# DLRM tower: seven one-hot tables instead of eight, a re-interleaved step schedule, padding zeroed in two parts, and a separate landing buffer for the last group's packed units

A Trainium2 kernel in raw Bass, reviewed for correctness before it was run.

## The reference

~~~python
import numpy as np
import jax
import jax.numpy as jnp
def _softmax(x, axis=-1):
    return jax.nn.softmax(x, axis=axis)
def _gelu(x):
    return jax.nn.gelu(x, approximate=True)
def _silu(x):
    return jax.nn.silu(x)
def _sigmoid(x):
    return jax.nn.sigmoid(x)
def _layernorm(x, axis=-1, eps=1e-05):
    m = jnp.mean(x, axis=axis, keepdims=True)
    v = jnp.var(x, axis=axis, keepdims=True)
    return (x - m) / jnp.sqrt(v + eps)
def _scatter_add(tgt, idx, src, axis=0):
    return tgt.at[idx].add(src)
def _segment_sum(src, seg, n):
    return jax.ops.segment_sum(src, seg, n)
kernel_name = 'mk_dlrm_tower_d1_rec_r8_f29b60'
def setup_inputs(seed: int=0):
    np.random.seed(seed)
    _w = jnp.asarray
    def _rec_inputs():
        import jax
        import jax.numpy as jnp
        _tk = jax.random.key(seed)
        ids = jnp.stack([jax.random.randint(jax.random.fold_in(_tk, 200 + f), (2048,), 0, v, jnp.int32) for f, v in enumerate([1000, 125000, 12500, 1250, 12500, 1000, 1250, 1000, 1000, 1000, 12500, 1000, 1250, 1250, 1250, 1000, 1000, 12500, 1250, 1250, 1000, 1000, 1250, 1000, 1250, 12500])], axis=1)
        tbl_0 = 0.05 * jax.random.normal(jax.random.fold_in(_tk, 500 + 0), (1000, 128), jnp.float32)
        tbl_1 = 0.05 * jax.random.normal(jax.random.fold_in(_tk, 500 + 1), (125000, 128), jnp.float32)
        tbl_2 = 0.05 * jax.random.normal(jax.random.fold_in(_tk, 500 + 2), (12500, 128), jnp.float32)
        tbl_3 = 0.05 * jax.random.normal(jax.random.fold_in(_tk, 500 + 3), (1250, 128), jnp.float32)
        tbl_4 = 0.05 * jax.random.normal(jax.random.fold_in(_tk, 500 + 4), (12500, 128), jnp.float32)
        tbl_5 = 0.05 * jax.random.normal(jax.random.fold_in(_tk, 500 + 5), (1000, 128), jnp.float32)
        tbl_6 = 0.05 * jax.random.normal(jax.random.fold_in(_tk, 500 + 6), (1250, 128), jnp.float32)
        tbl_7 = 0.05 * jax.random.normal(jax.random.fold_in(_tk, 500 + 7), (1000, 128), jnp.float32)
        tbl_8 = 0.05 * jax.random.normal(jax.random.fold_in(_tk, 500 + 8), (1000, 128), jnp.float32)
        tbl_9 = 0.05 * jax.random.normal(jax.random.fold_in(_tk, 500 + 9), (1000, 128), jnp.float32)
        tbl_10 = 0.05 * jax.random.normal(jax.random.fold_in(_tk, 500 + 10), (12500, 128), jnp.float32)
        tbl_11 = 0.05 * jax.random.normal(jax.random.fold_in(_tk, 500 + 11), (1000, 128), jnp.float32)
        tbl_12 = 0.05 * jax.random.normal(jax.random.fold_in(_tk, 500 + 12), (1250, 128), jnp.float32)
        tbl_13 = 0.05 * jax.random.normal(jax.random.fold_in(_tk, 500 + 13), (1250, 128), jnp.float32)
        tbl_14 = 0.05 * jax.random.normal(jax.random.fold_in(_tk, 500 + 14), (1250, 128), jnp.float32)
        tbl_15 = 0.05 * jax.random.normal(jax.random.fold_in(_tk, 500 + 15), (1000, 128), jnp.float32)
        tbl_16 = 0.05 * jax.random.normal(jax.random.fold_in(_tk, 500 + 16), (1000, 128), jnp.float32)
        tbl_17 = 0.05 * jax.random.normal(jax.random.fold_in(_tk, 500 + 17), (12500, 128), jnp.float32)
        tbl_18 = 0.05 * jax.random.normal(jax.random.fold_in(_tk, 500 + 18), (1250, 128), jnp.float32)
        tbl_19 = 0.05 * jax.random.normal(jax.random.fold_in(_tk, 500 + 19), (1250, 128), jnp.float32)
        tbl_20 = 0.05 * jax.random.normal(jax.random.fold_in(_tk, 500 + 20), (1000, 128), jnp.float32)
        tbl_21 = 0.05 * jax.random.normal(jax.random.fold_in(_tk, 500 + 21), (1000, 128), jnp.float32)
        tbl_22 = 0.05 * jax.random.normal(jax.random.fold_in(_tk, 500 + 22), (1250, 128), jnp.float32)
        tbl_23 = 0.05 * jax.random.normal(jax.random.fold_in(_tk, 500 + 23), (1000, 128), jnp.float32)
        tbl_24 = 0.05 * jax.random.normal(jax.random.fold_in(_tk, 500 + 24), (1250, 128), jnp.float32)
        tbl_25 = 0.05 * jax.random.normal(jax.random.fold_in(_tk, 500 + 25), (12500, 128), jnp.float32)
        _rk = jax.random.fold_in(_tk, 7)
        r_dense_features = -0.000520686 + 1.00062 * jax.random.normal(jax.random.fold_in(_rk, 101), (2048, 128), jnp.float32)
        W_top1 = 0.0405887 * jax.random.normal(jax.random.fold_in(_tk, 801), (607, 512), jnp.float32)
        W_top2 = 0.0441942 * jax.random.normal(jax.random.fold_in(_tk, 802), (512, 256), jnp.float32)
        W_top3 = 0.0625 * jax.random.normal(jax.random.fold_in(_tk, 803), (256, 1), jnp.float32)
        b_top1 = jnp.zeros((512,), jnp.float32)
        b_top2 = jnp.zeros((256,), jnp.float32)
        return (r_dense_features, ids, tbl_0, tbl_1, tbl_2, tbl_3, tbl_4, tbl_5, tbl_6, tbl_7, tbl_8, tbl_9, tbl_10, tbl_11, tbl_12, tbl_13, tbl_14, tbl_15, tbl_16, tbl_17, tbl_18, tbl_19, tbl_20, tbl_21, tbl_22, tbl_23, tbl_24, tbl_25, W_top1, b_top1, W_top2, b_top2, W_top3)
    r_dense_features, ids, tbl_0, tbl_1, tbl_2, tbl_3, tbl_4, tbl_5, tbl_6, tbl_7, tbl_8, tbl_9, tbl_10, tbl_11, tbl_12, tbl_13, tbl_14, tbl_15, tbl_16, tbl_17, tbl_18, tbl_19, tbl_20, tbl_21, tbl_22, tbl_23, tbl_24, tbl_25, W_top1, b_top1, W_top2, b_top2, W_top3 = _rec_inputs()
    def _L0_rec_setup():
        import jax, jax.numpy as jnp
        import numpy as np
        F = 26
        N = F + 1
        _TRIU_I, _TRIU_J = np.triu_indices(N, k=1)
        key = jax.random.key(seed)
        k1, k2 = jax.random.split(key)
        B, D = (2048, 128)
        dense_features = jax.random.normal(k1, (B, D), dtype=jnp.float32)
        sparse_features = jax.random.normal(k2, (B, F, D), dtype=jnp.float32)
        return {'dense_features': dense_features, 'sparse_features': sparse_features}
    _L0_rec_all = _L0_rec_setup()
    _L0_rec_in = {k: v for k, v in _L0_rec_all.items() if k in ()}
    del _L0_rec_all
    return {'r_dense_features': r_dense_features, 'ids': ids, 'tbl_0': tbl_0, 'tbl_1': tbl_1, 'tbl_2': tbl_2, 'tbl_3': tbl_3, 'tbl_4': tbl_4, 'tbl_5': tbl_5, 'tbl_6': tbl_6, 'tbl_7': tbl_7, 'tbl_8': tbl_8, 'tbl_9': tbl_9, 'tbl_10': tbl_10, 'tbl_11': tbl_11, 'tbl_12': tbl_12, 'tbl_13': tbl_13, 'tbl_14': tbl_14, 'tbl_15': tbl_15, 'tbl_16': tbl_16, 'tbl_17': tbl_17, 'tbl_18': tbl_18, 'tbl_19': tbl_19, 'tbl_20': tbl_20, 'tbl_21': tbl_21, 'tbl_22': tbl_22, 'tbl_23': tbl_23, 'tbl_24': tbl_24, 'tbl_25': tbl_25, 'W_top1': W_top1, 'b_top1': b_top1, 'W_top2': W_top2, 'b_top2': b_top2, 'W_top3': W_top3}
def reference(r_dense_features, ids, tbl_0, tbl_1, tbl_2, tbl_3, tbl_4, tbl_5, tbl_6, tbl_7, tbl_8, tbl_9, tbl_10, tbl_11, tbl_12, tbl_13, tbl_14, tbl_15, tbl_16, tbl_17, tbl_18, tbl_19, tbl_20, tbl_21, tbl_22, tbl_23, tbl_24, tbl_25, W_top1, b_top1, W_top2, b_top2, W_top3):
    import jax
    import jax.numpy as jnp
    def _L0_rec_ref(dense_features, sparse_features):
        import jax, jax.numpy as jnp
        import numpy as np
        F = 26
        N = F + 1
        _TRIU_I, _TRIU_J = np.triu_indices(N, k=1)
        combined = jnp.concatenate([dense_features[:, None, :], sparse_features], axis=1)
        interactions = jnp.einsum('bnd,bmd->bnm', combined, combined)
        interactions_flat = interactions[:, _TRIU_I, _TRIU_J]
        return jnp.concatenate([dense_features, interactions_flat], axis=1)
    e = jnp.stack([tbl_0[ids[:, 0]], tbl_1[ids[:, 1]], tbl_2[ids[:, 2]], tbl_3[ids[:, 3]], tbl_4[ids[:, 4]], tbl_5[ids[:, 5]], tbl_6[ids[:, 6]], tbl_7[ids[:, 7]], tbl_8[ids[:, 8]], tbl_9[ids[:, 9]], tbl_10[ids[:, 10]], tbl_11[ids[:, 11]], tbl_12[ids[:, 12]], tbl_13[ids[:, 13]], tbl_14[ids[:, 14]], tbl_15[ids[:, 15]], tbl_16[ids[:, 16]], tbl_17[ids[:, 17]], tbl_18[ids[:, 18]], tbl_19[ids[:, 19]], tbl_20[ids[:, 20]], tbl_21[ids[:, 21]], tbl_22[ids[:, 22]], tbl_23[ids[:, 23]], tbl_24[ids[:, 24]], tbl_25[ids[:, 25]]], axis=1)
    z = _L0_rec_ref(r_dense_features, e)
    z = z.reshape(z.shape[0], -1)
    h = jnp.concatenate([z, r_dense_features], axis=1)
    h = jnp.maximum(h @ W_top1 + b_top1, 0.0)
    h = jnp.maximum(h @ W_top2 + b_top2, 0.0)
    y = h @ W_top3
    return y
_drawn_inputs = setup_inputs
def setup_inputs(seed=0):
    import zlib
    import numpy as np
    out = dict(_drawn_inputs(seed))
    spreads = {'b_top1': (0.0, 0.1), 'b_top2': (0.0, 0.1)}
    factors = {}
    for name, (base, spread) in spreads.items():
        noise = np.random.default_rng([zlib.crc32(name.encode()), seed]).standard_normal(out[name].shape)
        drawn = base * np.exp(spread * noise) if base else spread * noise
        out[name] = jnp.asarray(drawn.astype(out[name].dtype))
    for name, factor in factors.items():
        out[name] = (out[name] * factor).astype(out[name].dtype)
    return out
~~~

## The kernel before

This version passed the check below.

~~~python
from contextlib import ExitStack
import numpy as np
import concourse.bass as bass
from concourse import mybir
F32 = mybir.dt.float32
F32R = mybir.dt.float32r
F16 = mybir.dt.float16
I32 = mybir.dt.int32
ALU = mybir.AluOpType
ACT = mybir.ActivationFunctionType
P = 128
TABLES = 26
N = TABLES + 1
B = 2048
HOT_ROWS = 1000
HOT = 8
ROWS = [1000, 125000, 12500, 1250, 12500, 1000, 1250, 1000, 1000, 1000, 12500, 1000, 1250, 1250, 1250, 1000, 1000,
        12500, 1250, 1250, 1000, 1000, 1250, 1000, 1250, 12500]
HOT_TABLES = [f for f in range(TABLES) if ROWS[f] == HOT_ROWS][:HOT]
GATHERED_TABLES = [f for f in range(TABLES) if f not in HOT_TABLES]
GATHERED = len(GATHERED_TABLES)
FEATURES = [0] + [1 + f for f in GATHERED_TABLES + HOT_TABLES]
HOT_FEATURE = 1 + GATHERED
HOT_P = 125
HOT_STEPS = HOT_ROWS // HOT_P
HALF_STEPS = HOT_STEPS // 2
LOOKUPS = 2 * HOT
TILE_COUNT = B // P
GROUP = 256
GROUPS = B // GROUP
TILES = GROUP // P
SLOTS = 2 * TILES
HALF = N // 2
UNITS = HALF + 1
CHUNKS = 3
UNIT_P = UNITS * N // CHUNKS
H1, H2 = 512, 256
H1_CHUNKS, H2_CHUNKS = H1 // P, H2 // P
BLOCK = 4
BLOCK_COLS = BLOCK * N
TILE_BLOCKS = P // BLOCK
GROUP_BLOCKS = GROUP // BLOCK
BANK_BLOCKS = 512 // BLOCK_COLS
ROUND_BLOCKS = BANK_BLOCKS
TILE_ROUNDS = TILE_BLOCKS // ROUND_BLOCKS
ROUNDS = TILES * TILE_ROUNDS
PER_BANK = 4
TILE_BANKS = -(-HOT_FEATURE // PER_BANK)
TRANSPOSE_USES = TILES * TILE_BANKS
MLP_USES = H1_CHUNKS + H2_CHUNKS + 1
STEPS = [
    "B0 G0 Q0 G1 H0 G2 H1 Q1 H2 G3 H3 Q2 G4 H4 S0 Q3 W0 G5 H5 W1 M0 G6 W2 M1 G7 M2 Q4 M3 H6 M4 M5".split(),
    "G0 M6 H7 G1 Q0 H8 G2 H9 Q1 G3 H10 G4 H11 Q2 G5 H12 W3 Q3 G6 H13 W4 H14 G7 Q4 H15".split(),
]
LAST_STEPS = [
    "G0 G1 G2 G3 G4 G5 G6 G7 S0 M0 M1 M2 M3 Q0 M4 Q1 M5 Q2 M6 Q3 Q4".split(),
    "G0 G1 G2 G3 G4 G5 G6 G7".split(),
]
FIRST_STEPS = "H0 H1 H2 Q0 H3 H4 H5 Q1 H6 H7 H8 Q2 H9 H10 H11 Q3 H12 H13 Q4 H14 H15".split()
WIDE = 32
def dlrm_tower(nc, dense, ids, hot_ids, row_numbers, tables, w1_dense, w1_again, w1_units, b1, w2, b2, w3, identity, late_rows, bounce, y):
    ctx = ExitStack()
    with ctx:
        def sb(name, shape, dtype):
            return ctx.enter_context(nc.sbuf_tensor(name, shape, dtype))
        def ps(name, shape):
            return ctx.enter_context(nc.psum_tensor(name, shape, F32))
        def sem(name):
            return ctx.enter_context(nc.semaphore(name))
        identity_sb = sb("identity_sb", [P, P], F32)
        late_sb = sb("late_sb", [P, HALF], I32)
        w1d_sb = sb("w1d_sb", [P, H1], F32)
        w1u_hi = sb("w1u_hi", [UNIT_P, CHUNKS, H1], F32R)
        w1u_lo = sb("w1u_lo", [UNIT_P, CHUNKS, H1], F32R)
        w2_hi = sb("w2_hi", [P, H1_CHUNKS, H2], F32R)
        w2_lo = sb("w2_lo", [P, H1_CHUNKS, H2], F32R)
        w3_sb = sb("w3_sb", [P, H2_CHUNKS], F32)
        b1_sb = sb("b1_sb", [P, H1_CHUNKS], F32)
        b2_sb = sb("b2_sb", [P, H2_CHUNKS], F32)
        ids_sb = sb("ids_sb", [P, SLOTS, TABLES], I32)
        rows = sb("rows", [P, TILES, HOT_FEATURE, P], F32)
        hot_ids_sb = sb("hot_ids_sb", [P, B], F16)
        selector = sb("selector", [P, HOT], F16)
        row_numbers_sb = sb("row_numbers_sb", [HOT_P, HOT_STEPS], F32)
        table_hi = sb("table_hi", [HOT_P, HOT, HOT_STEPS, P], F32R)
        table_lo = sb("table_lo", [HOT_P, HOT, HOT_STEPS, P], F32R)
        one_hot = sb("one_hot", [HOT_P, 2, HALF_STEPS, GROUP], F32R)
        embed_t = sb("embed_t", [P, SLOTS, P, WIDE], F32)
        units = sb("units", [P, 2, UNITS, GROUP_BLOCKS], F32)
        packed_hi = sb("packed_hi", [UNIT_P, CHUNKS, GROUP], F32R)
        packed_lo = sb("packed_lo", [UNIT_P, CHUNKS, GROUP], F32R)
        hidden1_hi = sb("hidden1_hi", [P, H1_CHUNKS, GROUP], F32R)
        hidden1_lo = sb("hidden1_lo", [P, H1_CHUNKS, GROUP], F32R)
        scratch = sb("scratch", [P, 4, GROUP], F32)
        y_sb = sb("y_sb", [P, TILE_COUNT], F32)
        packed_raw = scratch[0:UNIT_P, 0:CHUNKS, :]
        hidden1_raw = scratch[:, 0:2, :]
        hidden2 = scratch[:, 2:4, :]
        y_rows = scratch[0:TILE_COUNT, 0, 0:P]
        raw_tables = []
        for k in range(HOT):
            place = embed_t[0:HOT_P, TILES:SLOTS].rearrange("p t b f -> p (t b f)")
            at = place[:, k * HOT_STEPS * P:(k + 1) * HOT_STEPS * P]
            raw_tables.append(at.rearrange("p (j d) -> p j d", d=P))
        landing = [scratch[:, 0:2, :].rearrange("p c b -> p (c b)"), scratch[:, 2:4, :].rearrange("p c b -> p (c b)"),
                   units[:, 1].rearrange("p k q -> p (k q)")[:, 0:H1]]
        w1a_sb = landing[2]
        transpose_ps = ps("transpose_ps", [P, 2, PER_BANK, P])
        gram_ps = ps("gram_ps", [P, 2, 512])
        hot_ids_ps = ps("hot_ids_ps", [P, 512])
        hot_ps = ps("hot_ps", [P, 512])
        mlp_ps = ps("mlp_ps", [P, 2, 512])
        weights_loaded = sem("weights_loaded")
        pieces_loaded = sem("pieces_loaded")
        const_loaded = sem("const_loaded")
        ids_loaded = [sem(f"ids_loaded{i}") for i in range(SLOTS)]
        gathered = [[sem(f"gathered{i}_{u}") for u in range(TILE_BANKS)] for i in range(TILES)]
        dense_loaded = [sem(f"dense_loaded{i}") for i in range(TILES)]
        raw_loaded = [sem(f"raw_loaded{k}") for k in range(HOT)]
        hi_split = sem("hi_split")
        lo_split = sem("lo_split")
        hot_ids_zeroed = sem("hot_ids_zeroed")
        hot_ids_loaded = sem("hot_ids_loaded")
        selector_ready = sem("selector_ready")
        hot_ids_ready = sem("hot_ids_ready")
        one_hot_ready = sem("one_hot_ready")
        hot_ready = sem("hot_ready")
        hot_copied = sem("hot_copied")
        padding_zeroed = sem("padding_zeroed")
        weights_hi = sem("weights_hi")
        weights_lo = sem("weights_lo")
        w1_summed = sem("w1_summed")
        gathers_begun = sem("gathers_begun")
        rounds_begun = sem("rounds_begun")
        transposed = sem("transposed")
        embed_copied = sem("embed_copied")
        gram_ready = sem("gram_ready")
        late_copied = sem("late_copied")
        early_copied = sem("early_copied")
        units_stored = sem("units_stored")
        units_packed = sem("units_packed")
        units_hi = sem("units_hi")
        units_lo = sem("units_lo")
        hidden1_split = sem("hidden1_split")
        mlp_ready = sem("mlp_ready")
        mlp_copied = sem("mlp_copied")
        y_stored = sem("y_stored")
        pieces = [(landing[c][0:UNIT_P], w1u_hi[:, c, :], w1u_lo[:, c, :]) for c in range(CHUNKS)]
        pieces.append((scratch[:, :, :], w2_hi[:, :, :], w2_lo[:, :, :]))
        def features(u):
            return range(PER_BANK * u, min(HOT_FEATURE, PER_BANK * (u + 1)))
        def gathers(u):
            return [f for f in features(u) if f > 0]
        def gram_slot(i):
            return gram_ps[:, i % 2, 0:BANK_BLOCKS * BLOCK_COLS].rearrange("p (q s m) -> p q s m", s=BLOCK, m=N)
        def unit_slot(buf, s, r, first, last):
            at = units[32 * s:32 * s + 32, buf, first:last, r * ROUND_BLOCKS:(r + 1) * ROUND_BLOCKS]
            return at.rearrange("p k q -> p q k")
        block = ctx.enter_context(nc.Block())
        @block.sync
        def _(sp):
            def load_ids(t, slot):
                sp.dma_start(ids_sb[:, slot, :], ids[bass.ds(t * P, P), :]).then_inc(ids_loaded[slot], 16)
            def load_dense(t, t2):
                sp.dma_start(rows[:, t2, 0, :], dense[bass.ds(t * P, P), :]).then_inc(dense_loaded[t2], 16)
            def load_hot_table(k):
                sp.dma_start(raw_tables[k], tables[HOT_TABLES[k]].rearrange("(p j) d -> p j d", p=HOT_P)).then_inc(
                    raw_loaded[k], 16)
            def pack(g, buf):
                sp.wait_ge(early_copied, ROUNDS * (g + 1))
                for s in range(BLOCK):
                    sp.dma_start(bounce.rearrange("(n k) (s q) -> s n k q", n=N, s=BLOCK)[s],
                                 units[32 * s:32 * s + N, buf, :, :]).then_inc(units_stored, 16)
                sp.wait_ge(units_stored, 16 * BLOCK * (g + 1))
                sp.dma_start(packed_raw, bounce.rearrange("(p c) b -> p c b", c=CHUNKS)).then_inc(units_packed, 16)
            def group(g, buf, loads=(True, True)):
                for t2 in range(TILES):
                    if loads[0]:
                        sp.wait_ge(transposed, TRANSPOSE_USES * g + TILE_BANKS * (t2 + 1))
                        load_dense(TILES * (g + 1) + t2, t2)
                    if loads[1]:
                        load_ids(TILES * (g + 2) + t2, buf * TILES + t2)
                pack(g, buf)
            load_ids(0, 0)
            sp.dma_start(identity_sb[:, :], identity).then_inc(const_loaded, 16)
            sp.dma_start(row_numbers_sb[:, :], row_numbers).then_inc(const_loaded, 16)
            load_hot_table(0)
            load_hot_table(1)
            for slot in range(1, SLOTS):
                load_ids(slot, slot)
            for t2 in range(TILES):
                load_dense(t2, t2)
            sp.dma_start(late_sb[:, :], late_rows).then_inc(const_loaded, 16)
            for k in range(2, HOT):
                load_hot_table(k)
            for c in range(CHUNKS):
                sp.dma_start(pieces[c][0], w1_units.rearrange("(p c) h -> c p h", c=CHUNKS)[c]).then_inc(pieces_loaded, 16)
            sp.dma_start(w1d_sb[:, :], w1_dense).then_inc(weights_loaded, 16)
            sp.dma_start(b1_sb[:, :], b1).then_inc(weights_loaded, 16)
            sp.dma_start(b2_sb[:, :], b2).then_inc(weights_loaded, 16)
            sp.dma_start(w3_sb[:, :], w3).then_inc(weights_loaded, 16)
            sp.wait_ge(weights_lo, CHUNKS)
            sp.dma_start(scratch[:, :, :], w2.rearrange("(c p) h -> p c h", p=P)).then_inc(weights_loaded, 16)
            sp.dma_start(w1a_sb, w1_again).then_inc(weights_loaded, 16)
            with sp.Fori(0, GROUPS // 2 - 1) as i:
                group(2 * i, 0)
                group(2 * i + 1, 1)
            group(GROUPS - 2, 0, loads=(True, False))
            group(GROUPS - 1, 1, loads=(False, False))
            sp.wait_ge(mlp_copied, MLP_USES * GROUPS + 2)
            sp.dma_start(y.rearrange("(t p) c -> t (p c)", p=P), y_rows).then_inc(y_stored, 16)
            sp.wait_ge(y_stored, 16)
        @block.gpsimd
        def _(pool):
            def gather(i, slot, first):
                t2 = slot % TILES
                pool.wait_ge(ids_loaded[slot], 16 * (i + 1))
                if not first:
                    pool.sem_inc(gathers_begun, 1)
                for u in range(TILE_BANKS):
                    if not first:
                        pool.wait_ge(transposed, TILE_BANKS * (SLOTS * i + slot - TILES) + u + 1)
                        pool.sem_inc(gathers_begun, 1)
                    for f in gathers(u):
                        table = GATHERED_TABLES[f - 1]
                        nc.gpsimd.indirect_dma_start(
                            rows[:, t2, f, :], None, tables[table],
                            bass.IndirectOffsetOnAxis(ids_sb[:, slot, table:table + 1], 0)).then_inc(gathered[t2][u], 16)
            pool.wait_ge(hot_ids_zeroed, 1)
            nc.gpsimd.dma_start(hot_ids_sb[0:HOT, :], hot_ids).then_inc(hot_ids_loaded, 16)
            for slot in range(SLOTS):
                gather(0, slot, slot < TILES)
            with pool.Fori(1, TILE_COUNT // SLOTS) as i:
                for slot in range(SLOTS):
                    gather(i, slot, False)
        def next_tile(g, buf, t2):
            return (g, buf, 1) if t2 == 0 else (g + 1, 1 - buf, 0)
        @block.scalar
        def _(act):
            def embed_copy(g, buf, t2, u):
                use = t2 * TILE_BANKS + u
                act.wait_ge(transposed, TRANSPOSE_USES * g + use + 1)
                f = features(u)
                out = embed_t[:, buf * TILES + t2, :, f[0]:f[-1] + 1].rearrange("p b n -> p n b")
                nc.scalar.copy(out, transpose_ps[:, use % 2, 0:len(f), :]).then_inc(embed_copied, 1)
            def mlp_copy(g, buf, m):
                act.wait_ge(mlp_ready, MLP_USES * g + m + 1)
                src = mlp_ps[:, m % 2, 0:GROUP]
                if m < H1_CHUNKS:
                    if m >= 2:
                        act.wait_ge(hidden1_split, H1_CHUNKS * g + m - 1)
                    nc.scalar.activation(hidden1_raw[:, m % 2, :], src, ACT.Relu, bias=b1_sb[:, m:m + 1])
                    nc.scalar.activation(hidden1_hi[:, m, :], src, ACT.Relu, bias=b1_sb[:, m:m + 1]).then_inc(mlp_copied, 1)
                elif m < H1_CHUNKS + H2_CHUNKS:
                    c = m - H1_CHUNKS
                    nc.scalar.activation(hidden2[:, c, :].rearrange("p (q s) -> p s q", s=BLOCK),
                                         src.rearrange("p (s q) -> p s q", s=BLOCK),
                                         ACT.Relu, bias=b2_sb[:, c:c + 1]).then_inc(mlp_copied, 1)
                else:
                    nc.scalar.copy(y_sb[:, bass.ds(g * TILES, TILES)], src[:, 0:TILES]).then_inc(mlp_copied, 1)
            def units_upper(g):
                act.wait_ge(units_packed, 16 * (g + 1))
                nc.scalar.copy(packed_hi[:, :, :], packed_raw).then_inc(units_hi, 1)
            def late_columns(g, buf, r):
                act.wait_ge(gram_ready, ROUNDS * g + r + 1)
                for s in range(BLOCK):
                    last = nc.scalar.copy(unit_slot(buf, s, r, 0, UNITS), gram_slot(r)[32 * s:32 * s + 32, :, s, HALF:N])
                last.then_inc(late_copied, 1)
            def hot_copy(g, k, buf):
                act.wait_ge(hot_ready, LOOKUPS * g + 2 * (k + 1))
                out = embed_t[:, buf * TILES:(buf + 1) * TILES, :, HOT_FEATURE + k]
                nc.scalar.copy(out, hot_ps[:, 0:GROUP].rearrange("p (t b) -> p t b", t=TILES)).then_inc(hot_copied, 1)
            def group(g, buf, steps, mlp_before=True):
                for t2 in range(TILES):
                    for step, n in [(x[0], int(x[1:])) for x in steps[t2]]:
                        if step == "G":
                            late_columns(g, buf, t2 * TILE_ROUNDS + n)
                        elif step == "Q":
                            embed_copy(*next_tile(g, buf, t2), n)
                        elif step == "H" and n % 2 == 1:
                            hot_copy(g + 1, n // 2, 1 - buf)
                        elif step == "S" and mlp_before:
                            units_upper(g - 1)
                        elif step == "M" and mlp_before:
                            mlp_copy(g - 1, 1 - buf, n)
                        elif step == "W" and not mlp_before and n < len(pieces):
                            weights_upper(n)
            act.sem_inc(mlp_copied, 1)
            def split_hi(k):
                act.wait_ge(raw_loaded[k], 16)
                nc.scalar.copy(table_hi[:, k], raw_tables[k]).then_inc(hi_split, 1)
            def weights_upper(n):
                if n < CHUNKS:
                    act.wait_ge(pieces_loaded, 16 * CHUNKS)
                else:
                    act.wait_ge(weights_loaded, 16 * 6)
                loaded, hi, _ = pieces[n]
                nc.scalar.copy(hi, loaded).then_inc(weights_hi, 1)
            split_hi(0)
            for step, n in [(x[0], int(x[1:])) for x in FIRST_STEPS]:
                if step == "H" and n % 2 == 0 and n // 2 + 1 < HOT:
                    split_hi(n // 2 + 1)
                elif step == "H" and n % 2 == 1:
                    hot_copy(0, n // 2, 0)
                elif step == "Q":
                    embed_copy(0, 0, 0, n)
            group(0, 0, STEPS, False)
            with act.Fori(0, GROUPS // 2 - 1) as i:
                group(2 * i + 1, 1, STEPS)
                group(2 * i + 2, 0, STEPS)
            group(GROUPS - 1, 1, LAST_STEPS)
            units_upper(GROUPS - 1)
            for m in range(MLP_USES):
                mlp_copy(GROUPS - 1, 1, m)
            act.wait_ge(mlp_ready, MLP_USES * GROUPS + 1)
            nc.scalar.copy(y_rows, mlp_ps[0:TILE_COUNT, 1, 0:P]).then_inc(mlp_copied, 1)
        @block.vector
        def _(dve):
            def early_columns(g, buf, r):
                dve.wait_ge(late_copied, ROUNDS * g + r + 1)
                dve.sem_inc(rounds_begun, 1)
                for s in range(BLOCK):
                    rows_taken = late_sb[32 * s:32 * s + 32, None, :].to_broadcast([32, BANK_BLOCKS, HALF])
                    last = nc.vector.copy_predicated(unit_slot(buf, s, r, 1, UNITS), rows_taken,
                                                     gram_slot(r)[32 * s:32 * s + 32, :, s, 0:HALF])
                last.then_inc(early_copied, 1)
            def make_one_hot(g, n, first=False):
                k, half = n // 2, n % 2
                if not first:
                    dve.wait_ge(hot_ready, LOOKUPS * g + n - 1)
                if half == 0:
                    dve.wait_ge(hot_ids_ready, HOT * g + k + 1)
                steps = slice(half * HALF_STEPS, (half + 1) * HALF_STEPS)
                ids_over = hot_ids_ps[0:HOT_P, None, 0:GROUP].to_broadcast([HOT_P, HALF_STEPS, GROUP])
                numbers_over = row_numbers_sb[:, steps, None].to_broadcast([HOT_P, HALF_STEPS, GROUP])
                nc.vector.tensor_tensor(one_hot[:, half], ids_over, numbers_over, ALU.is_equal).then_inc(one_hot_ready, 1)
            def lower(whole, hi, lo):
                return nc.vector.tensor_tensor(lo, whole, hi.bitcast(F32), ALU.subtract)
            def split_lo(k):
                dve.wait_ge(hi_split, k + 1)
                lower(raw_tables[k], table_hi[:, k], table_lo[:, k]).then_inc(lo_split, 1)
            def units_lower(g):
                dve.wait_ge(units_hi, g + 1)
                lower(packed_raw, packed_hi[:, :, :], packed_lo[:, :, :]).then_inc(units_lo, 1)
            def hidden1_lower(g, m):
                dve.wait_ge(mlp_copied, MLP_USES * g + m + 2)
                lower(hidden1_raw[:, m % 2, :], hidden1_hi[:, m, :], hidden1_lo[:, m, :]).then_inc(hidden1_split, 1)
            def group(g, buf, steps, mlp_before=True):
                for t2 in range(TILES):
                    for step, n in [(x[0], int(x[1:])) for x in steps[t2]]:
                        if step == "G":
                            early_columns(g, buf, t2 * TILE_ROUNDS + n)
                        elif step == "B":
                            make_one_hot(g + 1, 0)
                            make_one_hot(g + 1, 1)
                        elif step == "H" and n + 2 < LOOKUPS:
                            make_one_hot(g + 1, n + 2)
                        elif step == "S" and mlp_before:
                            units_lower(g - 1)
                        elif step == "M" and mlp_before and n < H1_CHUNKS:
                            hidden1_lower(g - 1, n)
                        elif step == "W" and not mlp_before and n < len(pieces):
                            dve.wait_ge(weights_hi, n + 1)
                            lower(*pieces[n]).then_inc(weights_lo, 1)
                        elif step == "W" and not mlp_before and n == len(pieces):
                            dve.wait_ge(weights_loaded, 16 * 6)
                            nc.vector.tensor_tensor(w1d_sb[:, :], w1d_sb[:, :], w1a_sb, ALU.add).then_inc(w1_summed, 1)
            nc.vector.memset(hot_ids_sb[:, :], 0.0).then_inc(hot_ids_zeroed, 1)
            dve.wait_ge(const_loaded, 16 * 3)
            nc.vector.tensor_copy(selector[:, :], identity_sb[:, 0:HOT]).then_inc(selector_ready, 1)
            make_one_hot(0, 0, first=True)
            split_lo(0)
            make_one_hot(0, 1, first=True)
            for step, n in [(x[0], int(x[1:])) for x in FIRST_STEPS]:
                if step == "H" and n % 2 == 0 and n // 2 + 1 < HOT:
                    split_lo(n // 2 + 1)
                if step == "H" and n + 2 < LOOKUPS:
                    make_one_hot(0, n + 2)
            dve.wait_ge(lo_split, HOT)
            for slot in range(SLOTS):
                last = nc.vector.memset(embed_t[:, slot, :, N:WIDE], 0.0)
            last.then_inc(padding_zeroed, 1)
            group(0, 0, STEPS, False)
            with dve.Fori(0, GROUPS // 2 - 1) as i:
                group(2 * i + 1, 1, STEPS)
                group(2 * i + 2, 0, STEPS)
            group(GROUPS - 1, 1, LAST_STEPS)
            units_lower(GROUPS - 1)
            for m in range(H1_CHUNKS):
                hidden1_lower(GROUPS - 1, m)
        @block.tensor
        def _(pe):
            def transposes(g, buf, t2, u, first=False):
                use = t2 * TILE_BANKS + u
                if u == 0:
                    pe.wait_ge(dense_loaded[t2], 16 * (g + 1))
                pe.wait_ge(gathered[t2][u], 16 * len(gathers(u)) * (g + 1))
                if not (first and use < 2):
                    pe.wait_ge(embed_copied, TRANSPOSE_USES * g + use - 1)
                for i, f in enumerate(features(u)):
                    last = nc.tensor.transpose(transpose_ps[:, use % 2, i, :], rows[:, t2, f, :], identity_sb[:, :])
                last.then_inc(transposed, 1)
            def broadcast_ids(g, k):
                nc.tensor.matmul(hot_ids_ps[0:HOT_P, 0:GROUP], selector[:, k:k + 1].to_broadcast([P, HOT_P]),
                                 hot_ids_sb[:, bass.ds(g * GROUP, GROUP)],
                                 start=True, stop=True).then_inc(hot_ids_ready, 1)
            def look_up(g, n, first=False):
                k, half = n // 2, n % 2
                pe.wait_ge(one_hot_ready, LOOKUPS * g + n + 1)
                if half == 0 and first:
                    pe.wait_ge(lo_split, k + 1)
                if half == 0 and not (first and k == 0):
                    pe.wait_ge(hot_copied, HOT * g + k)
                for j in range(HALF_STEPS):
                    step = half * HALF_STEPS + j
                    for table in (table_hi, table_lo):
                        last = nc.tensor.matmul(hot_ps[:, 0:GROUP], table[:, k, step, :], one_hot[:, half, j, :],
                                                start=(step == 0 and table is table_hi),
                                                stop=(step == HOT_STEPS - 1 and table is table_lo))
                last.then_inc(hot_ready, 1)
                if half == 0 and k + 1 < HOT:
                    pe.wait_ge(one_hot_ready, LOOKUPS * g + n + 2)
                    broadcast_ids(g, k + 1)
            def gram(g, buf, t2, n, first):
                r = t2 * TILE_ROUNDS + n
                if n == 0:
                    done = (t2 + 1) * TILE_BANKS
                    pe.wait_ge(embed_copied, TRANSPOSE_USES * g + done)
                    pe.wait_ge(hot_copied, HOT * (g + 1))
                if not (first and r < 2):
                    pe.wait_ge(early_copied, ROUNDS * g + r - 1)
                slot = buf * TILES + t2
                for i in range(ROUND_BLOCKS):
                    b = n * ROUND_BLOCKS + i
                    last = nc.tensor.matmul(gram_ps[:, r % 2, i * BLOCK_COLS:(i + 1) * BLOCK_COLS],
                                            embed_t[:, slot, b * BLOCK:(b + 1) * BLOCK, :],
                                            embed_t[:, slot, b * BLOCK:(b + 1) * BLOCK, 0:N],
                                            start=True, stop=True)
                last.then_inc(gram_ready, 1)
            def dense_columns(buf):
                whole = embed_t[:, buf * TILES:(buf + 1) * TILES, :, 0]
                return whole.rearrange("p t (q s) -> p s t q", s=BLOCK)
            def three_products(out, w, x, start, stop):
                nc.tensor.matmul(out, w[0], x[0], start=start, stop=False)
                nc.tensor.matmul(out, w[0], x[1], start=False, stop=False)
                return nc.tensor.matmul(out, w[1], x[0], start=False, stop=stop)
            def mlp(g, buf, m):
                out = mlp_ps[:, m % 2, 0:GROUP]
                need = H1_CHUNKS + H2_CHUNKS if m == H1_CHUNKS + H2_CHUNKS else max(m - 1, 0)
                pe.wait_ge(mlp_copied, MLP_USES * g + need + 1)
                if m < H1_CHUNKS:
                    h = slice(m * P, (m + 1) * P)
                    nc.tensor.matmul(out, w1d_sb[:, h], dense_columns(buf), start=True, stop=False)
                    if m == 0:
                        pe.wait_ge(units_lo, g + 1)
                    for c in range(CHUNKS):
                        last = three_products(out, (w1u_hi[:, c, h], w1u_lo[:, c, h]),
                                              (packed_hi[:, c, :], packed_lo[:, c, :]), False, c == CHUNKS - 1)
                elif m < H1_CHUNKS + H2_CHUNKS:
                    if m == H1_CHUNKS:
                        pe.wait_ge(hidden1_split, H1_CHUNKS * (g + 1))
                    h = slice((m - H1_CHUNKS) * P, (m - H1_CHUNKS + 1) * P)
                    for c in range(H1_CHUNKS):
                        last = three_products(out, (w2_hi[:, c, h], w2_lo[:, c, h]),
                                              (hidden1_hi[:, c, :], hidden1_lo[:, c, :]), c == 0, c == H1_CHUNKS - 1)
                else:
                    for t in range(TILES):
                        for c in range(H2_CHUNKS):
                            last = nc.tensor.matmul(out[:, t:t + 1], hidden2[:, c, t * P:(t + 1) * P], w3_sb[:, c:c + 1],
                                                    start=(c == 0), stop=(c == H2_CHUNKS - 1))
                last.then_inc(mlp_ready, 1)
            def group(g, buf, steps, first=False):
                for t2 in range(TILES):
                    for step, n in [(x[0], int(x[1:])) for x in steps[t2]]:
                        if step == "G":
                            gram(g, buf, t2, n, first)
                        elif step == "Q":
                            transposes(*next_tile(g, buf, t2), n)
                        elif step == "B":
                            broadcast_ids(g + 1, 0)
                        elif step == "H":
                            look_up(g + 1, n)
                        elif step == "M" and not first:
                            mlp(g - 1, 1 - buf, n)
            pe.wait_ge(const_loaded, 16 * 3)
            pe.wait_ge(selector_ready, 1)
            pe.wait_ge(hot_ids_loaded, 16)
            broadcast_ids(0, 0)
            for step, n in [(x[0], int(x[1:])) for x in FIRST_STEPS]:
                if step == "H":
                    look_up(0, n, first=True)
                else:
                    transposes(0, 0, 0, n, first=True)
            pe.wait_ge(padding_zeroed, 1)
            group(0, 0, STEPS, first=True)
            pe.wait_ge(w1_summed, 1)
            pe.wait_ge(weights_loaded, 16 * 6)
            pe.wait_ge(weights_lo, len(pieces))
            with pe.Fori(0, GROUPS // 2 - 1) as i:
                group(2 * i + 1, 1, STEPS)
                group(2 * i + 2, 0, STEPS)
            group(GROUPS - 1, 1, LAST_STEPS)
            for m in range(MLP_USES):
                mlp(GROUPS - 1, 1, m)
            pe.wait_ge(mlp_copied, MLP_USES * GROUPS + 1)
            nc.tensor.transpose(mlp_ps[0:TILE_COUNT, 1, 0:P], y_sb[:, :], identity_sb[:, :]).then_inc(mlp_ready, 1)
def unit_rows():
    def pair(i, j):
        i, j = min(i, j), max(i, j)
        return P + i * N - i * (i + 1) // 2 + (j - i - 1)
    seen, rows = set(), -np.ones((N, UNITS), int)
    for k in range(UNITS):
        for n in range(N):
            m = k - 1 if k and k <= n < k + HALF else HALF + k
            row = pair(FEATURES[n], FEATURES[m]) if n != m else -1
            if row not in seen | {-1}:
                seen.add(row)
                rows[n, k] = row
    assert len(seen) == N * (N - 1) // 2
    return rows.reshape(-1)
def by_partition(x):
    return np.ascontiguousarray(x.reshape(-1, P).T)
def kernel(**inputs):
    import concourse.bacc as bacc
    from concourse.bass_utils import run_bass_kernel_spmd
    a = {name: np.asarray(x) for name, x in inputs.items()}
    pairs = P + N * (N - 1) // 2
    w1 = a["W_top1"]
    where = unit_rows()
    w1_units = np.zeros((UNITS * N, H1), w1.dtype)
    w1_units[where >= 0] = w1[where[where >= 0]]
    late = np.zeros((BLOCK, 32, HALF), np.int32)
    for k in range(1, UNITS):
        late[:, k:k + HALF, k - 1] = 1
    given = {
        "dense": a["r_dense_features"], "ids": a["ids"], "hot_ids": np.ascontiguousarray(a["ids"].T[HOT_TABLES]),
        "row_numbers": np.arange(HOT_ROWS, dtype=np.float32).reshape(HOT_P, HOT_STEPS),
        **{f"table{f}": a[f"tbl_{f}"] for f in range(TABLES)},
        "w1_dense": np.ascontiguousarray(w1[0:P]), "w1_again": np.ascontiguousarray(w1[pairs:]), "w1_units": w1_units,
        "b1": by_partition(a["b_top1"]), "w2": a["W_top2"], "b2": by_partition(a["b_top2"]), "w3": by_partition(a["W_top3"]),
        "identity": np.eye(P, dtype=np.float32), "late_rows": late.reshape(P, HALF),
    }
    nc = bacc.Bacc("TRN2", target_bir_lowering=False, num_devices=1)
    aps = {n: nc.dram_tensor(n, x.shape, mybir.dt.from_np(x.dtype), kind="ExternalInput").ap() for n, x in given.items()}
    y = nc.dram_tensor("y", (B, 1), F32, kind="ExternalOutput").ap()
    bounce = nc.dram_tensor("bounce", (UNITS * N, GROUP), F32, kind="Internal").ap()
    tables = [aps.pop(f"table{f}") for f in range(TABLES)]
    dlrm_tower(nc, tables=tables, bounce=bounce, y=y, **aps)
    result = run_bass_kernel_spmd(nc, [given], core_ids=[0])
    return result.results[0]["y"]
~~~

## The change

The change moves one 1000-row table from the one-hot matmul path to the gather path, which fills the fifth transpose bank and drops two look-ups per group. It re-interleaves the steps of the steady groups around the shorter look-up list. It also shortens the start: padding is zeroed early for slots 0 and 1 and later for slots 2 and 3, and the late-rows load gets its own semaphore. In the last group the gram rounds run first and the previous group's MLP runs after them, so the last pack's DMA round trip overlaps that MLP; its result lands in the idle `rows` buffer because `scratch` is still in use.

~~~diff
--- before.py
+++ after.py
@@ -12,9 +12,9 @@
 TABLES = 26
 N = TABLES + 1
 B = 2048
 HOT_ROWS = 1000
-HOT = 8
+HOT = 7
 ROWS = [1000, 125000, 12500, 1250, 12500, 1000, 1250, 1000, 1000, 1000, 12500, 1000, 1250, 1250, 1250, 1000, 1000,
         12500, 1250, 1250, 1000, 1000, 1250, 1000, 1250, 12500]
 HOT_TABLES = [f for f in range(TABLES) if ROWS[f] == HOT_ROWS][:HOT]
 GATHERED_TABLES = [f for f in range(TABLES) if f not in HOT_TABLES]
@@ -48,16 +48,16 @@
 TILE_BANKS = -(-HOT_FEATURE // PER_BANK)
 TRANSPOSE_USES = TILES * TILE_BANKS
 MLP_USES = H1_CHUNKS + H2_CHUNKS + 1
 STEPS = [
-    "B0 G0 Q0 G1 H0 G2 H1 Q1 H2 G3 H3 Q2 G4 H4 S0 Q3 W0 G5 H5 W1 M0 G6 W2 M1 G7 M2 Q4 M3 H6 M4 M5".split(),
-    "G0 M6 H7 G1 Q0 H8 G2 H9 Q1 G3 H10 G4 H11 Q2 G5 H12 W3 Q3 G6 H13 W4 H14 G7 Q4 H15".split(),
+    "B0 G0 Q0 G1 H0 G2 Q1 H1 G3 Q2 H2 G4 H3 Q3 G5 H4 S0 W0 Q4 G6 H5 M0 W1 G7 M1 H6 W2 M2 M3 H7".split(),
+    "G0 M4 G1 M5 Q0 G2 H8 M6 G3 H9 Q1 G4 H10 W5 Q2 H11 G5 H12 Q3 G6 H13 W3 Q4 G7 W4".split(),
 ]
 LAST_STEPS = [
-    "G0 G1 G2 G3 G4 G5 G6 G7 S0 M0 M1 M2 M3 Q0 M4 Q1 M5 Q2 M6 Q3 Q4".split(),
-    "G0 G1 G2 G3 G4 G5 G6 G7".split(),
+    "G0 Q0 G1 Q1 G2 Q2 G3 Q3 G4 Q4 G5 G6 G7".split(),
+    "G0 G1 G2 G3 G4 G5 G6 G7 S0 M0 M1 M2 M3 M4 M5 M6".split(),
 ]
-FIRST_STEPS = "H0 H1 H2 Q0 H3 H4 H5 Q1 H6 H7 H8 Q2 H9 H10 H11 Q3 H12 H13 Q4 H14 H15".split()
+FIRST_STEPS = "H0 H1 H2 Q0 H3 H4 H5 Q1 H6 H7 H8 Q2 H9 H10 H11 Q3 H12 H13 Q4".split()
 WIDE = 32
 def dlrm_tower(nc, dense, ids, hot_ids, row_numbers, tables, w1_dense, w1_again, w1_units, b1, w2, b2, w3, identity, late_rows, bounce, y):
     ctx = ExitStack()
     with ctx:
@@ -94,8 +94,9 @@
         scratch = sb("scratch", [P, 4, GROUP], F32)
         y_sb = sb("y_sb", [P, TILE_COUNT], F32)
         packed_raw = scratch[0:UNIT_P, 0:CHUNKS, :]
         hidden1_raw = scratch[:, 0:2, :]
+        last_packed_raw = rows[0:UNIT_P, 0, 0:2 * CHUNKS, :].rearrange("p (c x) d -> p c (x d)", c=CHUNKS)
         hidden2 = scratch[:, 2:4, :]
         y_rows = scratch[0:TILE_COUNT, 0, 0:P]
         raw_tables = []
         for k in range(HOT):
@@ -112,8 +113,9 @@
         mlp_ps = ps("mlp_ps", [P, 2, 512])
         weights_loaded = sem("weights_loaded")
         pieces_loaded = sem("pieces_loaded")
         const_loaded = sem("const_loaded")
+        late_loaded = sem("late_loaded")
         ids_loaded = [sem(f"ids_loaded{i}") for i in range(SLOTS)]
         gathered = [[sem(f"gathered{i}_{u}") for u in range(TILE_BANKS)] for i in range(TILES)]
         dense_loaded = [sem(f"dense_loaded{i}") for i in range(TILES)]
         raw_loaded = [sem(f"raw_loaded{k}") for k in range(HOT)]
@@ -165,23 +167,23 @@
                 sp.dma_start(rows[:, t2, 0, :], dense[bass.ds(t * P, P), :]).then_inc(dense_loaded[t2], 16)
             def load_hot_table(k):
                 sp.dma_start(raw_tables[k], tables[HOT_TABLES[k]].rearrange("(p j) d -> p j d", p=HOT_P)).then_inc(
                     raw_loaded[k], 16)
-            def pack(g, buf):
+            def pack(g, buf, landing):
                 sp.wait_ge(early_copied, ROUNDS * (g + 1))
                 for s in range(BLOCK):
                     sp.dma_start(bounce.rearrange("(n k) (s q) -> s n k q", n=N, s=BLOCK)[s],
                                  units[32 * s:32 * s + N, buf, :, :]).then_inc(units_stored, 16)
                 sp.wait_ge(units_stored, 16 * BLOCK * (g + 1))
-                sp.dma_start(packed_raw, bounce.rearrange("(p c) b -> p c b", c=CHUNKS)).then_inc(units_packed, 16)
-            def group(g, buf, loads=(True, True)):
+                sp.dma_start(landing, bounce.rearrange("(p c) b -> p c b", c=CHUNKS)).then_inc(units_packed, 16)
+            def group(g, buf, loads=(True, True), landing=packed_raw):
                 for t2 in range(TILES):
                     if loads[0]:
                         sp.wait_ge(transposed, TRANSPOSE_USES * g + TILE_BANKS * (t2 + 1))
                         load_dense(TILES * (g + 1) + t2, t2)
                     if loads[1]:
                         load_ids(TILES * (g + 2) + t2, buf * TILES + t2)
-                pack(g, buf)
+                pack(g, buf, landing)
             load_ids(0, 0)
             sp.dma_start(identity_sb[:, :], identity).then_inc(const_loaded, 16)
             sp.dma_start(row_numbers_sb[:, :], row_numbers).then_inc(const_loaded, 16)
             load_hot_table(0)
@@ -189,9 +191,9 @@
             for slot in range(1, SLOTS):
                 load_ids(slot, slot)
             for t2 in range(TILES):
                 load_dense(t2, t2)
-            sp.dma_start(late_sb[:, :], late_rows).then_inc(const_loaded, 16)
+            sp.dma_start(late_sb[:, :], late_rows).then_inc(late_loaded, 16)
             for k in range(2, HOT):
                 load_hot_table(k)
             for c in range(CHUNKS):
                 sp.dma_start(pieces[c][0], w1_units.rearrange("(p c) h -> c p h", c=CHUNKS)[c]).then_inc(pieces_loaded, 16)
@@ -205,9 +207,9 @@
             with sp.Fori(0, GROUPS // 2 - 1) as i:
                 group(2 * i, 0)
                 group(2 * i + 1, 1)
             group(GROUPS - 2, 0, loads=(True, False))
-            group(GROUPS - 1, 1, loads=(False, False))
+            group(GROUPS - 1, 1, loads=(False, False), landing=last_packed_raw)
             sp.wait_ge(mlp_copied, MLP_USES * GROUPS + 2)
             sp.dma_start(y.rearrange("(t p) c -> t (p c)", p=P), y_rows).then_inc(y_stored, 16)
             sp.wait_ge(y_stored, 16)
         @block.gpsimd
@@ -257,11 +259,11 @@
                                          src.rearrange("p (s q) -> p s q", s=BLOCK),
                                          ACT.Relu, bias=b2_sb[:, c:c + 1]).then_inc(mlp_copied, 1)
                 else:
                     nc.scalar.copy(y_sb[:, bass.ds(g * TILES, TILES)], src[:, 0:TILES]).then_inc(mlp_copied, 1)
-            def units_upper(g):
+            def units_upper(g, landing=packed_raw):
                 act.wait_ge(units_packed, 16 * (g + 1))
-                nc.scalar.copy(packed_hi[:, :, :], packed_raw).then_inc(units_hi, 1)
+                nc.scalar.copy(packed_hi[:, :, :], landing).then_inc(units_hi, 1)
             def late_columns(g, buf, r):
                 act.wait_ge(gram_ready, ROUNDS * g + r + 1)
                 for s in range(BLOCK):
                     last = nc.scalar.copy(unit_slot(buf, s, r, 0, UNITS), gram_slot(r)[32 * s:32 * s + 32, :, s, HALF:N])
@@ -308,9 +310,9 @@
             with act.Fori(0, GROUPS // 2 - 1) as i:
                 group(2 * i + 1, 1, STEPS)
                 group(2 * i + 2, 0, STEPS)
             group(GROUPS - 1, 1, LAST_STEPS)
-            units_upper(GROUPS - 1)
+            units_upper(GROUPS - 1, last_packed_raw)
             for m in range(MLP_USES):
                 mlp_copy(GROUPS - 1, 1, m)
             act.wait_ge(mlp_ready, MLP_USES * GROUPS + 1)
             nc.scalar.copy(y_rows, mlp_ps[0:TILE_COUNT, 1, 0:P]).then_inc(mlp_copied, 1)
@@ -323,8 +325,10 @@
                     rows_taken = late_sb[32 * s:32 * s + 32, None, :].to_broadcast([32, BANK_BLOCKS, HALF])
                     last = nc.vector.copy_predicated(unit_slot(buf, s, r, 1, UNITS), rows_taken,
                                                      gram_slot(r)[32 * s:32 * s + 32, :, s, 0:HALF])
                 last.then_inc(early_copied, 1)
+            def zero_padding(first_slot):
+                nc.vector.memset(embed_t[:, first_slot:first_slot + 2, :, N:WIDE], 0.0).then_inc(padding_zeroed, 1)
             def make_one_hot(g, n, first=False):
                 k, half = n // 2, n % 2
                 if not first:
                     dve.wait_ge(hot_ready, LOOKUPS * g + n - 1)
@@ -338,11 +342,11 @@
                 return nc.vector.tensor_tensor(lo, whole, hi.bitcast(F32), ALU.subtract)
             def split_lo(k):
                 dve.wait_ge(hi_split, k + 1)
                 lower(raw_tables[k], table_hi[:, k], table_lo[:, k]).then_inc(lo_split, 1)
-            def units_lower(g):
+            def units_lower(g, landing=packed_raw):
                 dve.wait_ge(units_hi, g + 1)
-                lower(packed_raw, packed_hi[:, :, :], packed_lo[:, :, :]).then_inc(units_lo, 1)
+                lower(landing, packed_hi[:, :, :], packed_lo[:, :, :]).then_inc(units_lo, 1)
             def hidden1_lower(g, m):
                 dve.wait_ge(mlp_copied, MLP_USES * g + m + 2)
                 lower(hidden1_raw[:, m % 2, :], hidden1_hi[:, m, :], hidden1_lo[:, m, :]).then_inc(hidden1_split, 1)
             def group(g, buf, steps, mlp_before=True):
@@ -364,10 +368,14 @@
                             lower(*pieces[n]).then_inc(weights_lo, 1)
                         elif step == "W" and not mlp_before and n == len(pieces):
                             dve.wait_ge(weights_loaded, 16 * 6)
                             nc.vector.tensor_tensor(w1d_sb[:, :], w1d_sb[:, :], w1a_sb, ALU.add).then_inc(w1_summed, 1)
+                        elif step == "W" and not mlp_before:
+                            dve.wait_ge(lo_split, HOT)
+                            zero_padding(TILES)
             nc.vector.memset(hot_ids_sb[:, :], 0.0).then_inc(hot_ids_zeroed, 1)
-            dve.wait_ge(const_loaded, 16 * 3)
+            zero_padding(0)
+            dve.wait_ge(const_loaded, 16 * 2)
             nc.vector.tensor_copy(selector[:, :], identity_sb[:, 0:HOT]).then_inc(selector_ready, 1)
             make_one_hot(0, 0, first=True)
             split_lo(0)
             make_one_hot(0, 1, first=True)
@@ -375,18 +383,15 @@
                 if step == "H" and n % 2 == 0 and n // 2 + 1 < HOT:
                     split_lo(n // 2 + 1)
                 if step == "H" and n + 2 < LOOKUPS:
                     make_one_hot(0, n + 2)
-            dve.wait_ge(lo_split, HOT)
-            for slot in range(SLOTS):
-                last = nc.vector.memset(embed_t[:, slot, :, N:WIDE], 0.0)
-            last.then_inc(padding_zeroed, 1)
+            dve.wait_ge(late_loaded, 16)
             group(0, 0, STEPS, False)
             with dve.Fori(0, GROUPS // 2 - 1) as i:
                 group(2 * i + 1, 1, STEPS)
                 group(2 * i + 2, 0, STEPS)
             group(GROUPS - 1, 1, LAST_STEPS)
-            units_lower(GROUPS - 1)
+            units_lower(GROUPS - 1, last_packed_raw)
             for m in range(H1_CHUNKS):
                 hidden1_lower(GROUPS - 1, m)
         @block.tensor
         def _(pe):
@@ -481,9 +486,9 @@
                         elif step == "H":
                             look_up(g + 1, n)
                         elif step == "M" and not first:
                             mlp(g - 1, 1 - buf, n)
-            pe.wait_ge(const_loaded, 16 * 3)
+            pe.wait_ge(const_loaded, 16 * 2)
             pe.wait_ge(selector_ready, 1)
             pe.wait_ge(hot_ids_loaded, 16)
             broadcast_ids(0, 0)
             for step, n in [(x[0], int(x[1:])) for x in FIRST_STEPS]:
@@ -494,8 +499,9 @@
             pe.wait_ge(padding_zeroed, 1)
             group(0, 0, STEPS, first=True)
             pe.wait_ge(w1_summed, 1)
             pe.wait_ge(weights_loaded, 16 * 6)
+            pe.wait_ge(padding_zeroed, 2)
             pe.wait_ge(weights_lo, len(pieces))
             with pe.Fori(0, GROUPS // 2 - 1) as i:
                 group(2 * i + 1, 1, STEPS)
                 group(2 * i + 2, 0, STEPS)
~~~

## The check

The check is the build for the chip, then a run in the instruction-level simulator with its race detector on. The run must end, and the outputs must be finite and agree with the reference within bounds. The ways it can end:

A. it passes
B. a data race: two accesses to the same memory (SBUF, PSUM or DRAM) that nothing orders, a PSUM bank conflict among them
C. a semaphore race: a wait that different increments can meet, or an increment or clear that is not ordered with a wait and can change what the wait sees
D. deadlock or hang: instructions wait on each other for ever, whether the build finds the cycle, the simulator stops, or the run times out
E. NaN or inf turns up in an output or on the way
F. wrong values: finite, but they differ from the reference by more than the check allows
G. a read of memory that was never written or still holds another tile's data, or an access out of bounds
H. the build refuses the kernel: no space, an operand or instruction that the hardware rules do not allow, or a check of the builder such as low-precision accumulation
I. the chip stops the program with an error

## The review, before the run

**Constants.** HOT = 7 gives 19 gathered tables, HOT_FEATURE = 20, TILE_BANKS = 5 and LOOKUPS = 14. Gathers per bank are 3+4+4+4+4 = 19. STEPS holds H0–H13, G0–G7 twice, Q0–Q4 twice, M0–M6 and W0–W5, each once where needed. `rows` grows by 1 KiB per partition and the two split tables shrink by 4 KiB each.

**Startup.** `const_loaded` now has exactly two DMAs and waits of 32. `late_loaded` is waited by the vector engine, the only reader of `late_sb`. `split_lo` runs for k = 0..6, and tensor's `look_up(0, 12)` waits for `lo_split` 7. Writes into slots 2 and 3 by `embed_copy` and `hot_copy` therefore follow the last read of the raw tables.

**Padding.** `zero_padding(0)` touches columns 27–31 of slots 0 and 1 only. `zero_padding(TILES)` waits for `lo_split` 7, and tensor waits for `padding_zeroed` 2 before group 1. Concurrent copies use columns 0–26. The earlier version already had such disjoint-column overlap and passed.

**Steady schedule.** Scalar, vector and tensor walk the same list, and each wait among them points to an earlier or equal step.
- M3 precedes the second tile's Q0, so `dense_columns` is read before column 0 is overwritten.
- M6 precedes G3 of the second tile, so `scratch` is free before pack(g).
- W3 precedes G7, so w2's landing area is read before pack(0) loads over it.
- W4's read of `units[:, 1]` is protected by `w1_summed`.
- `look_up`, `make_one_hot` and `broadcast_ids` counts balance at 14, 14 and 7 per group.

**Last landing.** `last_packed_raw` is [126, 3, 256] over six contiguous feature rows of tile slot 0. Tile 14's transposes finish in group 6, no later gather or dense load writes there, and `early_copied` 128 carries that order. `packed_hi` is rewritten only after scalar has seen `mlp_ready` for M6 of group 6.

**Least trusted: `bounce` between pack(6) and pack(7).** There is one `bounce` tensor. pack(g-1) ends with `sp.dma_start(landing, bounce...)` incrementing `units_packed`, and SP does not wait for it. pack(g) begins with `sp.wait_ge(early_copied, ROUNDS * (g + 1))` and then stores into `bounce`.

In groups 1–6 the order comes from S0. Scalar's `units_upper(g-1)` waits for `units_packed` at 16·g. Later `late_columns` calls follow it on scalar, so `late_copied`, then `early_copied`, then SP inherit that wait. The old LAST_STEPS kept this, with S0 in the first tile before the second tile's eight G steps.

The new LAST_STEPS puts S0 after the second tile's G7. In group 7, scalar issues all 16 `late_columns` before its wait for `units_packed` 112. Vector reaches `early_copied` 128 without that wait, because `units_lower(6)` also follows G7. Tensor waits on `units_lo` only at M0, after all grams. SP has no other wait in group 7 before these stores, since its loads are (False, False).

So the four stores `units → bounce` of pack(7) are unordered with pack(6)'s read of `bounce`. The new landing in `rows` removes the `scratch` conflict but leaves the DRAM buffer shared. Both DMAs leave from SP, but the Trainium skill's DMA page says that nothing orders DMAs across the 16 engines and that a completion semaphore is the ordering available.

In simulated time the read should finish long before the stores, so values would likely be right. An ordering-based detector still has no path between them.

A second consequence follows. pack(7)'s load also increments `units_packed`, unordered with pack(6)'s load, so the wait for 112 could in principle be met by a mixture. The conflicting stores are issued before that load, so the memory race should show first. A pass would need the detector to treat one queue's DMAs as ordered; the kernel's habit of separate semaphores, or waits for full totals, suggests otherwise.

Chances: A 0.16, B 0.62, C 0.13, D 0.03, E 0.01, F 0.02, G 0.01, H 0.02, I 0.00.

Forecast: B

## The result

The version failed with a data race.

~~~text
RaceCondition: Single-core race (core 0)
WRITE(bounce) without proper synchronization with prior op READ(bounce) that updates units_packed to 112, but this WRITE only waited on units_packed >= 96. Both are SDMA packets (numbered per (queue, engine) ring, over the whole run, in the order their producers registered them): prior is packets on HWDGE queue of SP (qSPDynamicHW) engines 0,1,2,3,4,5,6,7,8,9,10,11,12,13 (#85 on engine 0); current is packets on HWDGE queue of SP (qSPDynamicHW) engines 0,1,2,3,4,5,6,7,8 (#86 on engine 0): the two DMAs spray these bytes over their engines differently (or the simulator does not know which engine  [cut]
Prior Instruction I-205 :  SP DMACopy wait:S[units_stored]>=448 out=[dt.float32@scratch_set:[[1024, 126], [1, 768]]] in=[dt.float32@bounce_set:[[768, 126], [1, 768]]] queue=qSPDynamicHW mode=Copy oob_is_err=True cce_op=AluOpType.bypass single_packet=False ant_dge_precooked=True  update:S[units_packed]+=16
Current Instruction I-207 :  SP DMACopy wait:S[early_copied]>=128 out=[dt.float32@bounce_set:[[256, 378], [1, 1], [1, 64]]] in=[dt.float32@units_set+896:[[1792, 27], [64, 14], [1, 64]]] queue=qSPDynamicHW mode=Copy oob_is_err=True cce_op=AluOpType.bypass single_packet=False ant_dge_precooked=False  update:S[units_stored]+=16
~~~

## The repair

A later version passed the same check. Against the failing version:

~~~diff
--- before.py
+++ after.py
@@ -54,7 +54,7 @@
 ]
 LAST_STEPS = [
     "G0 Q0 G1 Q1 G2 Q2 G3 Q3 G4 Q4 G5 G6 G7".split(),
-    "G0 G1 G2 G3 G4 G5 G6 G7 S0 M0 M1 M2 M3 M4 M5 M6".split(),
+    "G0 G1 S0 G2 G3 G4 G5 G6 G7 M0 M1 M2 M3 M4 M5 M6".split(),
 ]
 FIRST_STEPS = "H0 H1 H2 Q0 H3 H4 H5 Q1 H6 H7 H8 Q2 H9 H10 H11 Q3 H12 H13 Q4".split()
 WIDE = 32
@@ -175,13 +175,17 @@
                                  units[32 * s:32 * s + N, buf, :, :]).then_inc(units_stored, 16)
                 sp.wait_ge(units_stored, 16 * BLOCK * (g + 1))
                 sp.dma_start(landing, bounce.rearrange("(p c) b -> p c b", c=CHUNKS)).then_inc(units_packed, 16)
-            def group(g, buf, loads=(True, True), landing=packed_raw):
+            def group(g, buf, loads=(True, True), last_weights=False, landing=packed_raw):
                 for t2 in range(TILES):
                     if loads[0]:
                         sp.wait_ge(transposed, TRANSPOSE_USES * g + TILE_BANKS * (t2 + 1))
                         load_dense(TILES * (g + 1) + t2, t2)
                     if loads[1]:
                         load_ids(TILES * (g + 2) + t2, buf * TILES + t2)
+                if last_weights:
+                    sp.wait_ge(weights_lo, CHUNKS)
+                    sp.dma_start(scratch[:, :, :], w2.rearrange("(c p) h -> p c h", p=P)).then_inc(weights_loaded, 16)
+                    sp.dma_start(w1a_sb, w1_again).then_inc(weights_loaded, 16)
                 pack(g, buf, landing)
             load_ids(0, 0)
             sp.dma_start(identity_sb[:, :], identity).then_inc(const_loaded, 16)
@@ -201,13 +205,13 @@
             sp.dma_start(b1_sb[:, :], b1).then_inc(weights_loaded, 16)
             sp.dma_start(b2_sb[:, :], b2).then_inc(weights_loaded, 16)
             sp.dma_start(w3_sb[:, :], w3).then_inc(weights_loaded, 16)
-            sp.wait_ge(weights_lo, CHUNKS)
-            sp.dma_start(scratch[:, :, :], w2.rearrange("(c p) h -> p c h", p=P)).then_inc(weights_loaded, 16)
-            sp.dma_start(w1a_sb, w1_again).then_inc(weights_loaded, 16)
-            with sp.Fori(0, GROUPS // 2 - 1) as i:
+            group(0, 0, last_weights=True)
+            group(1, 1)
+            with sp.Fori(1, GROUPS // 2 - 1) as i:
                 group(2 * i, 0)
                 group(2 * i + 1, 1)
             group(GROUPS - 2, 0, loads=(True, False))
+            sp.wait_ge(units_packed, 16 * (GROUPS - 1))
             group(GROUPS - 1, 1, loads=(False, False), landing=last_packed_raw)
             sp.wait_ge(mlp_copied, MLP_USES * GROUPS + 2)
             sp.dma_start(y.rearrange("(t p) c -> t (p c)", p=P), y_rows).then_inc(y_stored, 16)
~~~

## Which parts matter

Each of these was run through the same check:

- only the part of the repair at lines 57 to 57 (from `"G0 G1 G2 G3 G4 G5 G6 G7 S0 M0 M1 M2 M3 M4 M5 M6".split(),`) of the failing version: passed the check
- only the part of the repair at lines 178 to 178 (from `def group(g, buf, loads=(True, True), landing=packed_raw):`) of the failing version: failed with a data race, as before
- only the part of the repair at lines 211 to 211 (from `group(GROUPS - 1, 1, loads=(False, False), landing=last_packed_raw)`) of the failing version: passed the check

## Why

The fault is the place of `S0` in the new `LAST_STEPS`, together with the single `bounce` tensor that every group's pack uses.

Each `pack(g)` waits for `early_copied` at 16·(g+1). It then stores four blocks of `units` into `bounce`, waits for `units_stored`, and issues the load of `bounce` that increments `units_packed`. SP does not wait for that load. The next pack's stores overwrite `bounce`, so something else must order them after the load.

In groups 1 to 6 the order comes indirectly through `S0`. In group g, scalar's `units_upper(g-1)` waits for `units_packed` at 16·g. Scalar then runs its later `late_columns`, which raise `late_copied`. Vector's `early_columns` waits on that and raises `early_copied`, and SP's `pack(g)` waits on `early_copied`. `STEPS` has `S0` in the first tile, ahead of the whole second tile's rounds, so the chain holds.

The failing `LAST_STEPS` has `S0` after the second tile's `G7`. In group 7 scalar finishes all 16 rounds, and vector brings `early_copied` to 128, before either engine has met a wait that depends on the load of `pack(6)`. Tensor meets such a dependency only at `M0`, through `units_lo`. SP has none: with the last group's loads switched off, `early_copied` is its one wait before the stores.

The message gives the same numbers.
- The prior read waits for `units_stored` at 448 = 16·4·7 and brings `units_packed` to 112 = 16·7. It is the load of `pack(6)`.
- The current write waits for `early_copied` at 128 = 16·8. It stores 27 partitions of `units[:, 1]`, with no offset into `bounce`, so it is the first of the four stores of `pack(7)`.
- Its best knowledge is `units_packed` 96 = 16·6, which it inherits from `units_upper(5)` in group 6.

Both DMAs leave from SP, but the message puts the read on 14 engines and the write on 9. The Trainium skill's page "DMA: Bandwidth & Descriptors" gives the rule: the largest count up to 16 that divides both outer sizes. That is 14 for 126, and 9 for 378 against 27. The same bytes can therefore travel on different rings, and the shared issuer gives those no order.

Two parts of the repair each passed alone.
- **Line 57** moves `S0` to just after the second tile's `G1`. Scalar's wait for 112 now precedes rounds 10 to 15, so `early_copied` cannot reach 128 without it.
- **Line 211** adds `sp.wait_ge(units_packed, 16 * (GROUPS - 1))`, so SP itself waits for 112 before `pack(7)`.

Both are real cures, since each places the full completion count of the read ahead of the stores. Either also orders the load of `pack(7)` after that of `pack(6)`, so scalar's wait for 112 cannot be met by a mixture of the two. One of them suffices; the repair carries both.

The signature change at line 178 alone failed as before. The `last_weights` block, the moved `w2` and `w1_again` loads and the peeled first two groups do not touch the order on `bounce` between packs 6 and 7. Moving those loads was not run by itself.

The runs do not settle whether the failing version's values would have been wrong, because the check stopped at the race. They also do not show whether the `units_packed` mixture would have been reported next.

## On a chip

It could do harm: a store of `pack(7)` that landed before `pack(6)` had finished reading would put group 7's interactions into group 6's outputs, with nothing in the kernel to detect it. This rests on the Trainium skill's DMA page, which says that nothing orders DMAs across the 16 engines and that the completion semaphore is the ordering available. No chip run is shown, and the 16 gram rounds of group 7 probably make the window unlikely to be hit, though nothing shown measures it.

## The review in hindsight

The review named the right buffer, the right pair of DMAs and the right letter. The step that decided it was following the indirect order for the steady groups, "Scalar's `units_upper(g-1)` waits for `units_packed` at 16·g", and then asking whether that wait still came before `early_copied` 128 once `S0` stood after `G7`. It also noticed that the new landing in `rows` frees `scratch` but leaves `bounce` shared.

One point was left open that the code could have narrowed. The review wrote that "A pass would need the detector to treat one queue's DMAs as ordered" and did not count the engines. The load's outer size is 126, which gives 14 engines. The store's sizes are 378 rows of `bounce` and 27 partitions of `units`, which give 9. With different engine counts, even a detector that trusted the order within one ring would have no order for the bytes that the two DMAs move on different engines, so the chance left for a pass could have been smaller.

## What to carry to other kernels

When a step is moved in a schedule, list every order that its waits provided to other engines, and check that each still comes before the access it protected; here a scalar wait was the only thing ordering two DMAs from SP. Giving one buffer of a chain a private copy does not separate the others, so check each shared buffer, DRAM scratch included. Two DMAs from one queue are not ordered by that queue when they spray the shared bytes over their engines differently: count the engines each uses, and where the counts differ, put a wait on the first one's full completion count ahead of overwriting what it reads.
